# A change to a kernel

A Trainium2 kernel in raw Bass. Each change is traced through the code before it is run; then its result is given, and at the end why.

## The inputs

From the reference program:

~~~python
kernel_name = 'mk_gnn_preln_d4_gnn_r16_25f08c'
~~~

The reference program's inputs, by name, type and shape:

~~~text
x: float32 [6250, 256]
src: int32 [100000]
dst: int32 [100000]
edge_attr_128: float32 [100000, 128]
edge_type_16: int32 [100000]
edge_weight: float32 [100000]
node_vec1: float32 [6250, 1]
node_vec1_n2: float32 [6250, 1]
L0_gnn_weight: float32 [256, 256]
L0_gnn_b: float32 [256]
L1_gnn_z_in: float32 [512, 256]
L1_gnn_z_out: float32 [512, 256]
L1_gnn_W_cent: float32 [1, 256]
L1_gnn_b_cent: float32 [256]
L1_gnn_W_vor: float32 [1, 256]
L1_gnn_b_vor: float32 [256]
L1_gnn_W_sum: float32 [128, 256]
L1_gnn_b_sum: float32 [256]
L2_gnn_wq: float32 [256, 256]
L2_gnn_bq: float32 [256]
L2_gnn_wk: float32 [256, 256]
L2_gnn_bk: float32 [256]
L2_gnn_wv: float32 [256, 256]
L2_gnn_bv: float32 [256]
L2_gnn_ws: float32 [256, 256]
L2_gnn_bs: float32 [256]
L2_gnn_we: float32 [1, 1]
L2_gnn_be: float32 [1]
L2_gnn_g1: float32 [256]
L2_gnn_b1: float32 [256]
L2_gnn_g2: float32 [256]
L2_gnn_b2: float32 [256]
L2_gnn_w_ff1: float32 [256, 512]
L2_gnn_b_ff1: float32 [512]
L2_gnn_w_ff2: float32 [512, 256]
L2_gnn_b_ff2: float32 [256]
L3_gnn_relvectors: float32 [16, 256]
L3_gnn_w_ih: float32 [768, 256]
L3_gnn_w_hh: float32 [768, 256]
L3_gnn_b_ih: float32 [768]
L3_gnn_b_hh: float32 [768]
~~~

## The kernel

This version passes the check below. Parts that the changes do not touch are left out, as marked.

~~~python
from contextlib import ExitStack
import concourse.bass as bass
from concourse import mybir
F32 = mybir.dt.float32
BF16 = mybir.dt.bfloat16
I32 = mybir.dt.int32
U16 = mybir.dt.uint16
ALU = mybir.AluOpType
ACT = mybir.ActivationFunctionType
AX = mybir.AxisListType
SP_E, PE_E, DVE_E, ACT_E = (mybir.EngineType.SP, mybir.EngineType.PE, mybir.EngineType.DVE,
                             mybir.EngineType.Activation)
P = 128
NODES, D = 6250, 256
# ... lines 15 to 23 left out
UNROLL = 8
# ... lines 25 to 27 left out
TILES = -(-(-(-EDGES // P) + BLOCKS) // (2 * UNROLL)) * 2 * UNROLL
# ... lines 29 to 39 left out
DW = D + 16
TURN_BLOCKS = 6
ROUNDS = [len(range(k, BLOCKS, TURN_BLOCKS)) for k in range(TURN_BLOCKS)]
RELS = 16
# ... lines 44 to 64 left out
def in_turns(eng, count, unroll, *steps, begin=None, peeled=1):
# ... lines 66 to 81 left out
    straight(range(turns * unroll, count + max(lag for lag, _ in steps)))
def woven(eng, *steps, nodes=(), once=None, begin=None):
# ... lines 84 to 86 left out
    lag = max(l for l, _ in steps) if steps else 0
    far = max((pos for pos, _ in nodes), default=0)
# ... lines 89 to 130 left out
def build(nc, A, OUT):
    with ExitStack() as whole:
        def sem(name):
            return nc.alloc_semaphore(name=name)
        def sb(ctx, name, shape, dt=F32):
            return ctx.enter_context(nc.sbuf_tensor(name, shape, dt))
        def ps(ctx, name, shape, dt=F32):
            bank = ctx.enter_context(nc.psum_tensor(name, [P, BANK // mybir.dt.size(dt)], dt))
            n = 1
            for s in shape[1:]:
                n *= s
            if len(shape) == 2:
                return bank[0:shape[0], 0:n]
            return bank[0:shape[0], 0:n].rearrange("p (a b) -> p a b", a=shape[1])
# ... lines 145 to 162 left out
        env = dict(nc=nc, A=A, OUT=OUT, c=c, sb=sb, ps=ps, sem=sem, h0_rows=h0_rows, dram=dram,
# ... lines 164 to 177 left out
def prepare(env):
    nc, A, c, sb, ps, sem = (env[k] for k in ("nc", "A", "c", "sb", "ps", "sem"))
# ... lines 180 to 196 left out
    with nc.cleanup_on_exit(), ExitStack() as ctx:
# ... lines 198 to 267 left out
        p_total = ps(ctx, "p_total", [P, BLOCKS])
        p_base = ps(ctx, "p_base", [P, BLOCKS])
        p_deg = ps(ctx, "p_deg", [P, BLOCKS])
        p_fall = ps(ctx, "p_fall", [P, 1])
        p_win = ps(ctx, "p_win", [P, 4, P])
# ... lines 273 to 301 left out
        with nc.Block() as block:
            @block.sync
            def _(sp):
# ... lines 305 to 355 left out
                row = table_rows["db"][0:TILES, :].rearrange("t o -> o t")
                sp.dma_start(c["dblk"][:, PAD:PAD + TILES], row).then_inc(dblk_loaded, 16)
# ... lines 358 to 370 left out
            def _(gp):
# ... lines 372 to 457 left out
            def _(ac):
                def complete(turn):
                    for h in range(2):
# ... lines 461 to 464 left out
                        nc.scalar.activation(pos_slot[:, ks], pos["src"][:, bass.ds(step, HALF)], ACT.Copy).then_inc(act, 1)
                        nc.scalar.activation(rec[:, ks, SRC:DST], meta[:, bass.ds(step, HALF), SRC_M:DST_M], ACT.Copy).then_inc(act, 1)
                        nc.scalar.activation(rec[:, ks, DST].bitcast(I32), meta[:, bass.ds(step, HALF), DST_M], ACT.Copy).then_inc(act, 1)
                        ac.wait_ge(act, turn * 6 + h * 3 + 3)
                        ac.nop().then_inc(rec_ready, 1)
                def normalise(i):
                    nc.scalar.activation(H[:, bass.ds(i, 1), :], X[:, bass.ds(i, 1), :], ACT.Relu,
                                         bias=nmr[:, bass.ds(i, 1)], scale=rstd[:, bass.ds(i, 1)]).then_inc(h0_ready, 1)
                ac.wait_ge(hi_ready, 1)
                junk = cum[:].bitcast(BF16).rearrange("p (a t) -> p a t", a=2)
                def sign_sum(i, k, opening, g):
                    if not opening or k >= 2:
                        ac.wait_ge(act_counted, i - 1)
                    nc.scalar.activation(junk[:, k % 2, :], hi[:], ACT.Sign, bias=edge[:, bass.ds(i + 1, 1)], scale=-1.0,
# ... lines 479 to 493 left out
            def _(pe):
# ... lines 495 to 520 left out
            def _(ve):
# ... lines 522 to 683 left out
                for _ in range(FILLERS):
# ... lines 685 to 697 left out
def sources_and_layers_0_1(env):
    nc, A, c, sb, ps, sem = (env[k] for k in ("nc", "A", "c", "sb", "ps", "sem"))
    acc = env["nodes"]
    R, H = SLOT, UNROLL
# ... lines 702 to 710 left out
    with nc.cleanup_on_exit(), ExitStack() as ctx:
        rec = sb(ctx, "s_rec", [P, R, REC])
        row = sb(ctx, "s_row", [P, R, D])
# ... lines 714 to 751 left out
        sums = [ps(ctx, f"s_sums{k}", [P, 512]) for k in range(BANKS)]
        p_t = ps(ctx, "p_t", [P, DC + 1, P])
        p_o = ps(ctx, "p_o", [P, 2 * D])
        p_g = ps(ctx, "p_g", [P, 2 * D])
        p_q = ps(ctx, "p_q", [P, D + 1])
# ... lines 757 to 760 left out
        summed, block_added = sem("s_summed"), sem("s_added")
# ... lines 762 to 765 left out
        S = {n: sem("n_" + n) for n in names}
# ... lines 767 to 776 left out
        def ranked(q, engine):
            _, (b,) = nc.values_load_multi_w_load_instructions(
# ... lines 779 to 785 left out
        with nc.Block() as block:
            @block.sync
            def _(sp):
# ... lines 789 to 797 left out
                def load_firsts(i, k):
                    if k % 4 == 0 and not (isinstance(i, int) and i >= TILES):
                        _, firsts[:] = nc.values_load_multi_w_load_instructions(
                            start[0:1, bass.ds(i, 4)], engines=(SP_E,), min_val=0, max_val=EDGES,
                            skip_runtime_bounds_check_because=START_RANGE)
                def load_records(i, k, opening, g):
                    if not opening or k >= R:
                        sp.wait_ge(summed, i - R + 1)
# ... lines 806 to 846 left out
            def _(gp):
                def gather(i, k, opening, g):
                    own_wait(gp, rec_in[k % R], turn_of(k, g) * 16 + 16)
                    gp.indirect_dma_start(out=row[:, k % R, :], out_offset=None, in_=env["h0_rows"],
# ... lines 851 to 872 left out
            def _(pe):
                def sum_rows(i, k, opening, g):
# ... lines 875 to 879 left out
                    nc.tensor.matmul(bank[:, 0:D], hotw[:, k % H, :], row[:, k % R, :], start=True, stop=True)
                    nc.tensor.matmul(bank[:, D:NW], hot[:, k % H, :], rec[:, k % R, 0:ED + 1],
                                     start=True, stop=True).then_inc(summed, 1)
# ... lines 883 to 893 left out
                def multiply_weights():
# ... lines 895 to 901 left out
                    for j in range(DC):
                        last = nc.tensor.matmul(p_q, bqs[:, j, :], wkT[:, j, :], start=j == 0, stop=j == DC - 1)
# ... lines 904 to 938 left out
                def h2_times_qk(q, k, first):
# ... lines 940 to 942 left out
                    for j in range(DC):
                        last = nc.tensor.matmul(p_q, turned_h[:, j, :], qk[:, j, :], start=j == 0, stop=j == DC - 1)
# ... lines 945 to 951 left out
            def _(ac):
                def copy_weights(n):
                    t, k = (wqT, wkT)[n // DC], n % DC
                    def step():
                        ac.wait_ge(S["w_turned"], n + 1)
                        nc.scalar.activation(t[:, :, k * P:(k + 1) * P], p_t[:, 0:DC, :], ACT.Copy).then_inc(S["w_copied"], 1)
                    return step
                def copy_product():
                    ac.wait_ge(S["w_turned"], 2 * DC + 3)
                    for k, t in enumerate((p_o, p_g)):
                        nc.scalar.activation(qk[:, k, :], t[:, 0:D + 1], ACT.Copy, scale=SCALE).then_inc(S["w_copied"], 1)
                    nc.scalar.activation(qkb[:], p_q, ACT.Copy, scale=SCALE).then_inc(S["w_copied"], 1)
                def stage(q, k, first):
# ... lines 965 to 972 left out
                    nc.scalar.activation(staged[:], at(acc, b), ACT.Copy).then_inc(S["staged"], 1)
# ... lines 974 to 979 left out
                    nc.scalar.activation(vec[:], vecs[:, bass.ds(b * P, P)], ACT.Copy).then_inc(S["vec_in"], 1)
                    nc.scalar.activation(deg[:, 0:1], indeg[:, bass.ds(b, 1)], ACT.Copy).then_inc(S["indeg_in"], 1)
                def copy_turned(q, k, first):
# ... lines 983 to 985 left out
                    nc.scalar.activation(turned[:], p_t, ACT.Copy).then_inc(S["copied"], 1)
# ... lines 987 to 991 left out
                def norm_x1(q, k, first):
# ... lines 993 to 995 left out
                    nc.scalar.activation(h1[:], xv[:, k, :], ACT.Relu, bias=nmr[:, 0, :], scale=rstd[:, 0, :]).then_inc(S["h1_ready"], 1)
                def norm_x2(q, k, first):
# ... lines 998 to 1001 left out
                    nc.scalar.activation(h2[:], xv[:, k, :], ACT.Relu, bias=nmr[:, 1, :], scale=rstd[:, 1, :]).then_inc(S["h2_ready"], 1)
                def copy_h2(q, k, first):
# ... lines 1004 to 1007 left out
                    nc.scalar.activation(turned_h[:], p_t[:, 0:DC, :], ACT.Copy).then_inc(S["h2_copied"], 1)
# ... lines 1009 to 1013 left out
            def _(ve):
# ... lines 1015 to 1027 left out
                def load_blocks(i, k):
                    if k % H == 0:
                        _, blocks[:] = nc.values_load_multi_w_load_instructions(
                            blk[0:1, bass.ds(i + (PAD - LAG), H)], engines=(DVE_E,), min_val=0, max_val=BLOCKS - 1,
                            skip_runtime_bounds_check_because=BLOCK_RANGE)
                def hots(i, k, opening, g):
                    ve.wait_ge(rec_in[k % R], turn_of(k, g) * 16 + 16)
                    if not opening or k >= H:
                        ve.wait_ge(summed, i - H + 1)
# ... lines 1037 to 1042 left out
                def add(i, k, opening, g):
                    b = blocks[(k + LAG) % H]
                    ve.wait_ge(summed, i + 1)
# ... lines 1046 to 1088 left out
                    ve.wait_ge(S["terms_ready"], q + 1)
                    nc.vector.tensor_tensor(xv[:, k, :], xv[:, k, :], added[:], ALU.add).then_inc(S["x2_ready"], 1)
                def statistics(m, ready):
                    def step(q, k, first):
                        own_wait(ve, S[ready], q + 1)
                        nc.vector.bn_stats(st[:, m, :], xv[:, k, :]).then_inc(stated[m], 1)
                    return step
                def average(m):
                    def step(q, k, first):
                        if not first:
                            ve.wait_ge(with_eps[m], q)
                            ve.wait_ge(scaled[m], q)
                        own_wait(ve, stated[m], q + 1)
                        nc.vector.bn_aggr(mv[:, m, :], st[:, m, :]).then_inc(averaged[m], 1)
                    return step
                def add_eps(m):
                    def step(q, k, first):
                        ve.wait_ge(averaged[m], q + 1)
                        if not first:
                            ve.wait_ge(rooted[m], q)
                        nc.vector.tensor_scalar(vare[:, m, :], mv[:, m, 1:2], EPS, None, ALU.add).then_inc(with_eps[m], 1)
                    return step
                def shift(m):
                    def step(q, k, first):
                        ve.wait_ge(rooted[m], q + 1)
                        ve.wait_ge(averaged[m], q + 1)
                        if not first:
                            ve.wait_ge(S["h1_ready" if m == 0 else "h2_ready"], q)
                        nc.vector.tensor_scalar(nmr[:, m, :], mv[:, m, 0:1], rstd[:, m, :], -1.0,
                                                ALU.mult, ALU.mult).then_inc(scaled[m], 1)
                    return step
                def make_q(q, k, first):
                    b = ranked(q, DVE_E)
                    ve.wait_ge(S["h2_qk"], q + 1)
                    if first:
                        ve.wait_ge(S["w_copied"], 2 * DC + 3)
                    ve.wait_ge(S["staged"], q + 1)
                    nc.vector.tensor_tensor(at(acc, b)[:, 0:D + 1], p_q, qkb[:], ALU.add).then_inc(S["q_ready"], 1)
                woven(ve, (LAG, add), (1, weigh), (0, hots), once={24: [key_bias]}, begin=load_blocks,
                      nodes=[(DVE_LEAD + p, s) for p, s in (
                          (QUERY, make_q), (SHIFT2, shift(1)), (EPS2, add_eps(1)), (AVG2, average(1)), (STAT2, statistics(1, "x2_ready")),
                          (X2, make_x2), (H1, add_h1), (SHIFT1, shift(0)), (G2, add_gate(1, "gate_added1", "terms_ready")),
                          (G1, add_gate(0, "z_added", "gate_added1")), (Z2, add_z(1, "z_added1", "z_added")),
                          (Z1, add_z(0, "edge_terms", "z_added1")), (EPS1, add_eps(0)), (AVG1, average(0)), (STAT1, statistics(0, "x1_ready")),
                          (X1, make_x1), (DEGREE, out_degree))])
def attention(env):
    nc, A, c, sb, ps, sem = (env[k] for k in ("nc", "A", "c", "sb", "ps", "sem"))
    query, acc = env["nodes"], env["sums"]
    R = 4 * UNROLL
    F = 2 * UNROLL
    Q = 4
    RW = D + 2
# ... lines 1141 to 1149 stand in the diff
        return g * (R // Q) + (k // Q)
    def aligned(lag):
        return -(-lag // Q) * Q
    with nc.cleanup_on_exit(), ExitStack() as ctx:
        idx = sb(ctx, "a_idx", [P, R], I32)
        row = sb(ctx, "a_row", [P, R, RW])
# ... lines 1156 to 1162 stand in the diff
        m = sb(ctx, "a_m", [P, Q + TILES])
        reset = sb(ctx, "a_reset", [P, TILES], BF16)
        drop = sb(ctx, "a_drop", [P, F])
# ... lines 1166 to 1175 stand in the diff
        row_in = [sem(f"a_row_in{k}") for k in range(R)]
        locs_in = [sem(f"a_locs_in{k}") for k in range(2)]
        filled = sem("a_filled")
        with nc.Block() as block:
            @block.sync
            def _(sp):
                sp.dma_start(web[:, 0:1], A["L2_gnn_we"].broadcast_to([P, 1])).then_inc(S["loaded"], 16)
                sp.dma_start(web[:, 1:2], A["L2_gnn_be"].rearrange("(a b) -> a b", a=1).broadcast_to([P, 1])
                             ).then_inc(S["loaded"], 16)
                sp.dma_start(m[:, 0:TILES].bitcast(I32), env["table_rows"]["db"][0:TILES, :].rearrange("t o -> o t")
                             .broadcast_to([P, TILES])).then_inc(S["blocks"], 16)
                sp.wait_ge(S["loaded"], 32)
                sp.wait_ge(S["blocks"], 16)
                def load_locs(i, k, opening, g):
                    if k % Q:
                        return
                    if not opening or k >= 2 * Q:
                        sp.wait_ge(S["hotT_ready"], group(k, g) - 1)
                    sp.dma_start(locs[:, k // Q % 2, :], env["dloc_rows"][bass.ds(i, Q), :].rearrange("(a t) n -> a (t n)", a=1)
                                 .broadcast_to([P, Q * P])).then_inc(locs_in[k // Q % 2], 16)
                in_turns(sp, TILES, R, (0, load_locs))
            @block.gpsimd
            def _(gp):
                nc.gpsimd.memset(row[:, :, D:D + 1], 1.0).then_inc(S["ones"], 1)
                def gather(i, k, opening, g):
                    if k % Q == 0:
                        own_wait(gp, S["idx_ready"], group(k, g) + 1)
                    if not opening:
                        own_wait(gp, S["summed"], i - R + 1)
                    gp.indirect_dma_start(out=row[:, k, 0:D], out_offset=None, in_=env["h2_rows"],
                                          in_offset=bass.IndirectOffsetOnAxis(ap=idx[:, k:k + 1], axis=0)
                                          ).then_inc(row_in[k], 16)
                in_turns(gp, TILES, R, (0, gather))
            @block.scalar
            def _(ac):
                ac.wait_ge(S["loaded"], 32)
                def indices(i, k, opening, g):
                    if k % Q:
                        return
                    if not opening:
                        ac.wait_ge(S["dotted"], i - (R - Q))
                    nc.scalar.activation(idx[:, k:k + Q], c["dsrc"][:, bass.ds(i, Q)], ACT.Copy).then_inc(S["idx_ready"], 1)
                def edge_weights(i, k, opening, g):
                    if k % Q:
                        return
                    nc.scalar.activation(row[:, k:k + Q, D + 1], c["dwgt"][:, bass.ds(i, Q)], ACT.Identity,
                                         scale=web[:, 0:1], bias=web[:, 1:2]).then_inc(S["ew_ready"], 1)
                def make_far(i, k, opening, g):
                    if not opening or k >= Q:
                        ac.wait_ge(S["masked"], i - Q + 1)
                    nc.scalar.activation(far[:, k % Q, :], c["iota"][:], ACT.Square, bias=c["dloc"][:, bass.ds(i, 1)],
                                         scale=-1.0).then_inc(S["far_ready"], 1)
                def mask(i, k, opening, g):
                    ac.wait_ge(S["far_ready"], i + 1)
                    ac.wait_ge(S["dotted"], i + 1)
                    if not opening or k >= F:
                        ac.wait_ge(S["summed"], i - F + 1)
                    nc.scalar.activation(masked[:, k % F, :], far[:, k % Q, :], ACT.Identity, scale=-FAR,
                                         bias=score[:, k % F:k % F + 1]).then_inc(S["masked"], 1)
                def fades(i, k, opening, g):
                    if not whole(k):
                        return
                    f = k % F
                    ac.wait_ge(S["capped"], group(k, g) + 1)
                    nc.scalar.activation(fade[:, f - (Q - 1):f + 1], drop[:, f - (Q - 1):f + 1], ACT.Exp).then_inc(S["faded"], 1)
                def negate(i, k, opening, g):
                    if not whole(k):
                        return
                    f = k % F
                    ac.wait_ge(S["looked_up"], i + 1)
                    nc.scalar.activation(mneg[:, f - (Q - 1):f + 1], p_l, ACT.Copy, scale=-1.0).then_inc(S["m_negated"], 1)
                def parts(i, k, opening, g):
                    if k % Q == 0:
                        ac.wait_ge(S["m_negated"], group(k, g) + 1)
                    ac.wait_ge(S["mask_turned"], i + 1)
                    nc.scalar.activation(masked[:, k % F, :], masked[:, k % F, :], ACT.Exp,
                                         bias=mneg[:, k % F:k % F + 1]).then_inc(S["part_ready"], 1)
                in_turns(ac, TILES, R, (AHEAD + NEGATE, negate), (AHEAD + PART, parts),
                         (AHEAD + MASK, mask), (AHEAD + FADE, fades), (AHEAD + FAR_A, make_far), (0, indices), (0, edge_weights))
            @block.tensor
            def _(pe):
                pe.wait_ge(S["ones"], 1)
                blocks = []
                def load_blocks(n, k):
                    if k % F == 0 and not (isinstance(n, int) and n >= TILES + ASK):
                        _, blocks[:] = nc.values_load_multi_w_load_instructions(
                            c["dblk"][0:1, bass.ds(n + (PAD - aligned(ASK)), F + Q)],
                            engines=(PE_E,), min_val=0, max_val=BLOCKS - 1,
                            skip_runtime_bounds_check_because=BLOCK_RANGE)
# ... lines 1265 to 1274 stand in the diff
                    if k % Q == 0 and (not opening or k >= 2 * Q):
                        pe.wait_ge(S["maxed"], group(k, g) - 1)
                    nc.tensor.transpose(p_m[k // Q % 2][:, k % Q, :], masked[:, k % F, :], c["ident"][:]).then_inc(S["mask_turned"], 1)
                def look_up(i, k, opening, g):
                    if k % Q == 0:
                        pe.wait_ge(S["running"], group(k, g) + 1)
                        if not opening or k >= Q:
                            pe.wait_ge(S["m_negated"], group(k, g))
                    nc.tensor.matmul(p_l[:, k % Q:k % Q + 1], hotT[:, k % F, :], m[:, bass.ds(i + Q, 1)],
                                     start=True, stop=True).then_inc(S["looked_up"], 1)
                def sum_rows(i, k, opening, g):
                    pe.wait_ge(S["part_ready"], i + 1)
# ... lines 1287 to 1299 stand in the diff
                nc.vector.memset(reset[:, 0:1], 0.0).then_inc(S["begun"], 1)
                ve.wait_ge(S["blocks"], 16)
                blk = m[:, 0:TILES].bitcast(I32)
                nc.vector.tensor_tensor(reset[:, 1:TILES], blk[:, 1:TILES], blk[:, 0:TILES - 1], ALU.not_equal
                                        ).then_inc(S["begun"], 1)
                ve.wait_ge(S["begun"], 4)
                nc.vector.tensor_scalar(reset[:], reset[:], RESET, None, ALU.mult).then_inc(S["begun"], 1)
                nc.vector.memset(m[:, 0:Q], LOWEST).then_inc(S["begun"], 1)
                ve.wait_ge(S["begun"], 6)
                blocks = []
                def load_blocks(n, k):
                    if k % F == 0 and not (isinstance(n, int) and n >= TILES + ADD):
                        _, blocks[:] = nc.values_load_multi_w_load_instructions(
                            c["dblk"][0:1, bass.ds(n + (PAD - aligned(ADD)), F + Q)],
                            engines=(DVE_E,), min_val=0, max_val=BLOCKS - 1,
                            skip_runtime_bounds_check_because=BLOCK_RANGE)
                def make_hot(i, k, opening, g):
                    if k % Q == 0:
                        ve.wait_ge(locs_in[k // Q % 2], g * (R // Q * 8) + (k // (2 * Q) * 16 + 16))
                        if not opening or k >= F:
                            ve.wait_ge(S["looked_up"], i - F + Q)
                        nc.vector.tensor_scalar(hotT[:, k % F:k % F + Q, :].rearrange("p a n -> p (a n)"), locs[:, k // Q % 2, :],
                                                c["pidx"][:, 0:1], None, ALU.is_equal).then_inc(S["hotT_ready"], 1)
                def dots(i, k, opening, g):
                    if k % Q == 0:
                        ve.wait_ge(S["ew_ready"], group(k, g) + 1)
                    ve.wait_ge(S["asked"], i + 1)
# ... lines 1327 to 1333 stand in the diff
                    return slice(k % F - (Q - 1), k % F + 1)
                def maxima(i, k, opening, g):
                    if whole(k):
                        ve.wait_ge(S["mask_turned"], i + 1)
                        nc.vector.tensor_reduce(tmax[:, mine(k)], p_m[k // Q % 2], AX.X, ALU.max).then_inc(S["maxed"], 1)
                def running_maximum(i, k, opening, g):
                    if whole(k):
                        ve.wait_ge(S["maxed"], group(k, g) + 1)
                        nc.vector.tensor_tensor_scan(m[:, bass.ds(i + 1, Q)], reset[:, bass.ds(i - (Q - 1), Q)], tmax[:, mine(k)],
                                                     m[:, bass.ds(i, 1)], ALU.add, ALU.max).then_inc(S["running"], 1)
                def drops(i, k, opening, g):
                    if whole(k):
                        ve.wait_ge(S["running"], group(k, g) + 1)
                        nc.vector.tensor_tensor(drop[:, mine(k)], m[:, bass.ds(i, Q)], m[:, bass.ds(i + 1, Q)], ALU.subtract
                                                ).then_inc(S["dropped"], 1)
                def caps(i, k, opening, g):
                    if whole(k):
                        ve.wait_ge(S["dropped"], group(k, g) + 1)
                        nc.vector.tensor_scalar(drop[:, mine(k)], drop[:, mine(k)], 0.0, None, ALU.min).then_inc(S["capped"], 1)
                def add(i, k, opening, g):
                    b = blocks[(k + ADD) % F + aligned(ADD) - ADD]
                    ve.wait_ge(S["summed"], i + 1)
                    if k % Q == 0:
# ... lines 1357 to 1363 stand in the diff
def layer_2(env):
    nc, A, c, sb, ps, sem = (env[k] for k in ("nc", "A", "c", "sb", "ps", "sem"))
    sums = env["sums"]
    val = env["nodes"]
    TB = TURN_BLOCKS
    F = 2 * D
    FC = F // P
    STAGE, TURN, COPY, PROJECT, RES1, SCALE1, NORM1, Y, TURN_Y, COPY_Y, FF_IN, HIDDEN, FF_OUT, RES2, SCALE2, NORM2, \
        X3, SCALE3, H3 = range(19)
    PEELED = -(-(H3 + TB) // TB)
    AHEAD = 3
    with nc.cleanup_on_exit(), ExitStack() as ctx:
        wv = sb(ctx, "e_wv", [P, DC, D])
        ws = sb(ctx, "e_ws", [P, DC, D])
        w1 = sb(ctx, "e_w1", [P, DC, F])
        w2 = sb(ctx, "e_w2", [P, FC, D])
        b_ff1 = sb(ctx, "b_ff1_cols", [P, FC])
        vec = {n: sb(ctx, "e_" + n, [P, D]) for n in ("bv", "bs", "g1", "b1", "g2", "b2", "b_ff2")}
        hin = sb(ctx, "e_hin", [P, TB, D])
        hin_t = sb(ctx, "e_hin_t", [P, TB, DC, P])
        xin = sb(ctx, "e_xin", [P, TB, D])
        staged = sb(ctx, "e_staged", [P, 2, D])
        turned = sb(ctx, "e_turned", [P, 2, DC, P])
        biased = sb(ctx, "e_biased", [P, 2, D])
        norm1 = sb(ctx, "e_norm1", [P, 2, D])
        y = sb(ctx, "e_y", [P, 2, D])
        turned_y = sb(ctx, "e_turned_y", [P, 2, DC, P])
        hid = sb(ctx, "e_hid", [P, 2, FC, P])
        norm2 = sb(ctx, "e_norm2", [P, 2, D])
        h3 = sb(ctx, "e_h3", [P, TB, D])
        half = sb(ctx, "e_half", [P, 1])
        inv, coef = (sb(ctx, "e_" + n, [P, BLOCKS]) for n in ("inv", "coef"))
        st, mv, rstd, nmr = (sb(ctx, "e_" + n, [P, 3, TB, w]) for n, w in (("st", 6), ("mv", 2), ("rstd", 1), ("nmr", 1)))
        p_t = ps(ctx, "e_p_t", [P, DC, P])
        p_ty = ps(ctx, "e_p_ty", [P, DC, P])
        p_o = [ps(ctx, f"e_p_o{k}", [P, D]) for k in range(2)]
        p_f = [ps(ctx, f"e_p_f{k}", [P, FC, P]) for k in range(2)]
        p_y = [ps(ctx, f"e_p_y{k}", [P, D]) for k in range(2)]
        names = ("loaded", "half", "inv_ready", "staged", "turned", "copied", "projected", "biased", "res1", "res1_done",
                 "norm1", "y_scaled", "y_ready", "y_biased", "y_turned", "y_copied", "hid_in", "hid_ready",
                 "ffn", "res2", "norm2", "x3_scaled", "x3_biased", "x3_ready", "h3_ready", "coef1")
        S = {n: sem("e_" + n) for n in names}
        stated, averaged, with_eps, rooted, scaled = ([sem(f"e_{n}{m}") for m in range(3)]
                                                      for n in ("stated", "averaged", "with_eps", "rooted", "scaled"))
        h2_in = [sem(f"e_h2_in{k}") for k in range(TB)]
        x2_in = [sem(f"e_x2_in{k}") for k in range(TB)]
        h2t_in = [sem(f"e_h2t_in{k}") for k in range(TB)]
        h3_stored = [sem(f"e_h3_stored{k}") for k in range(TB)]
        LOADS = 5 + len(vec)
        def row(name):
            return A[name].rearrange("(a d) -> a d", a=1)
        def kchunks(ap):
# ... lines 1416 to 1420 left out
        with nc.Block() as block:
            @block.sync
            def _(sp):
# ... lines 1424 to 1427 left out
                for n, t in vec.items():
                    sp.dma_start(t[:], row("L2_gnn_" + n).broadcast_to([P, D])).then_inc(S["loaded"], 16)
# ... lines 1430 to 1449 left out
            def _(gp):
# ... lines 1451 to 1458 left out
                def scale(m):
# ... lines 1460 to 1468 left out
                in_turns(gp, BLOCKS, TB, (SCALE3, scale(2)), (SCALE2, scale(1)), (SCALE1, scale(0)), (PROJECT, add_bs),
                         peeled=PEELED)
            @block.tensor
            def _(pe):
# ... lines 1473 to 1516 left out
            def _(ac):
                ac.wait_ge(S["inv_ready"], 2)
                def stage(i, k, opening, g):
                    if not opening or k >= 2:
                        ac.wait_ge(S["turned"], i - 1)
                    nc.scalar.activation(staged[:, k % 2, :], flat(sums[:, blk(i), 0:D]), ACT.Copy,
                                         scale=inv[:, blk(i)]).then_inc(S["staged"], 1)
                def copy_rows(i, k, opening, g):
# ... lines 1525 to 1527 left out
                    nc.scalar.activation(turned[:, k % 2, :, :], p_t, ACT.Copy).then_inc(S["copied"], 1)
                def normalise(m, slots, used, out):
                    def step(i, k, opening, g):
# ... lines 1531 to 1533 left out
                        nc.scalar.activation(slots[:, k % 2, :], flat(val[:, blk(i), 0:D]), ACT.Identity,
                                             bias=nmr[:, m, k, :], scale=rstd[:, m, k, :]).then_inc(S[out], 1)
                    return step
                def copy_y(i, k, opening, g):
# ... lines 1538 to 1540 left out
                    nc.scalar.activation(turned_y[:, k % 2, :, :], p_ty, ACT.Copy).then_inc(S["y_copied"], 1)
# ... lines 1542 to 1548 left out
                def norm_x3(i, k, opening, g):
# ... lines 1550 to 1552 left out
                    nc.scalar.activation(h3[:, k, :], flat(val[:, blk(i), 0:D]), ACT.Relu, bias=nmr[:, 2, k, :],
                                         scale=rstd[:, 2, k, :]).then_inc(S["h3_ready"], 1)
# ... lines 1555 to 1558 left out
            def _(ve):
# ... lines 1560 to 1615 left out
def relations_and_layer_3(env):
    nc, A, c, sb, ps, sem = (env[k] for k in ("nc", "A", "c", "sb", "ps", "sem"))
    sums, x3, out = env["sums"], env["nodes"], env["OUT"]
    R, H = SLOT, UNROLL
# ... lines 1620 to 1622 left out
    RW = RELS + 1
    STAGE, TURN, COPY, RZ, N, SIGMOID, CAND, TANH, STATE = 3, 5, 6, 7, 12, 13, 15, 17, 19
    with nc.cleanup_on_exit(), ExitStack() as ctx:
        idx = sb(ctx, "r_idx", [P, 2 * R], I32)
        row = sb(ctx, "r_row", [P, R, DW])
# ... lines 1628 to 1631 left out
        relw = sb(ctx, "g_relw", [RW, G])
# ... lines 1633 to 1637 left out
        typT = sb(ctx, "g_typT", [RW, P])
# ... lines 1639 to 1642 left out
        p_s = [ps(ctx, f"r_p_s{k}", [P, DW]) for k in range(4)]
        p_t = ps(ctx, "g_p_t", [P, 2 * DC, P])
        p_y = ps(ctx, "g_p_y", [RELS, P])
        p_rz = ps(ctx, "g_p_rz", [P, 2 * D])
        p_n = ps(ctx, "g_p_n", [P, 2 * D])
        names = ("idx_ready", "hot_ready", "summed", "added", "cleared", "loaded", "ones", "w_turned", "w_copied",
                 "bias", "bias_in", "staged", "turned", "copied", "rz_in", "n_in", "rz_ready", "cand1", "cand2",
                 "cand_in", "new_ready", "s1", "s2", "s3", "done", "rest_stored")
        S = {n: sem("g_" + n) for n in names}
# ... lines 1652 to 1656 left out
        def ranked(q, engine):
            _, (b,) = nc.values_load_multi_w_load_instructions(
# ... lines 1659 to 1664 left out
        with nc.Block() as block:
            @block.sync
            def _(sp):
# ... lines 1668 to 1679 left out
                sp.dma_start(relw[RELS:RW, :], b_ih[:]).then_inc(S["bias_in"], 16)
# ... lines 1681 to 1695 left out
            def _(gp):
                nc.gpsimd.memset(typT[:], 1.0).then_inc(S["ones"], 1)
                def gather(i, k, opening, g):
                    if k % 4 == 0:
                        own_wait(gp, S["idx_ready"], g * (WOVEN // 4) + (k // 4 + 1))
                    if not opening or k >= R:
                        own_wait(gp, S["summed"], i - R + 1)
                    gp.indirect_dma_start(out=row[:, k % R, 0:D], out_offset=None, in_=env["h3_rows"],
# ... lines 1704 to 1707 left out
            def _(pe):
# ... lines 1709 to 1731 left out
                def sum_rows(i, k, opening, g):
# ... lines 1733 to 1736 left out
                    nc.tensor.matmul(p_s[k % 4], hot[:, k % H, :], row[:, k % R, :], start=True, stop=True).then_inc(S["summed"], 1)
# ... lines 1738 to 1778 left out
                      nodes=[(TURN, turn)] + [(RZ + m, reset_update(m)) for m in range(2 * DC + 1)]
                      + [(N + m, candidate_sums(m)) for m in range(3)])
            @block.scalar
            def _(ac):
                def indices(i, k, opening, g):
                    if k % 4:
                        return
                    if not opening:
                        for j in range(k, k + 4):
                            ac.wait_ge(row_in[j % R], g * 32 + (j // R - 1) * 16)
                    nc.scalar.activation(idx[:, k:k + 4], c["dsrc"][:, bass.ds(i, 4)], ACT.Copy).then_inc(S["idx_ready"], 1)
                def copy_weights(n):
                    w, r = divmod(n, G // P // 2)
                    def step():
                        ac.wait_ge(S["w_turned"], n + 1)
                        nc.scalar.activation(wT[("ih", "hh")[w]][:, :, 2 * r * P:(2 * r + 2) * P],
                                             p_t.rearrange("p (j q) n -> p j (q n)", j=DC), ACT.Copy).then_inc(S["w_copied"], 1)
                    return step
                def copy_relations():
                    ac.wait_ge(S["w_turned"], 7)
                    nc.scalar.activation(relT[:], p_t[:, 0:DC, 0:RELS], ACT.Copy).then_inc(S["w_copied"], 1)
                def copy_projected():
                    ac.wait_ge(S["w_turned"], 9)
                    nc.scalar.activation(relw[0:RELS, 0:2 * D], p_rz[0:RELS, :], ACT.Copy).then_inc(S["w_copied"], 1)
                    nc.scalar.activation(relw[0:RELS, 2 * D:G], p_n[0:RELS, 0:D], ACT.Copy).then_inc(S["w_copied"], 1)
                def stage(q, k, first):
                    b = ranked(q, ACT_E)
                    ac.wait_ge(S["added"], q * SLOT + SLOT * FIRST)
                    if not first:
                        ac.wait_ge(S["turned"], q)
                    nc.scalar.activation(staged[:], at(sums, b), ACT.Copy).then_inc(S["staged"], 1)
                def copy_turned(q, k, first):
                    ac.wait_ge(S["turned"], q + 1)
                    if first:
                        ac.wait_ge(S["ones"], 1)
                    else:
                        ac.wait_ge(S["n_in"], q)
                    nc.scalar.activation(turned[:], p_t, ACT.Copy).then_inc(S["copied"], 1)
                    nc.scalar.activation(typT[0:RELS, :], p_y, ACT.Copy).then_inc(S["copied"], 1)
                def sigmoids(q, k, first):
                    ac.wait_ge(S["rz_in"], q + 1)
                    if not first:
                        ac.wait_ge(S["done"], q)
                    nc.scalar.activation(rz[:], p_rz, ACT.Sigmoid).then_inc(S["rz_ready"], 1)
                def candidate(q, k, first):
                    ac.wait_ge(S["cand_in"], q + 1)
                    if not first:
                        ac.wait_ge(S["done"], q)
                    nc.scalar.activation(new[:], cand[:], ACT.Tanh).then_inc(S["new_ready"], 1)
                once = {AHEAD + 9 + 4 * n: [copy_weights(n)] for n in range(6)}
                once[AHEAD + 37], once[AHEAD + 41] = [copy_relations], [copy_projected]
                woven(ac, (0, indices), once=once,
                      nodes=[(AHEAD + TANH, candidate), (AHEAD + SIGMOID, sigmoids), (AHEAD + COPY, copy_turned),
# ... lines 1832 to 1838 stand in the diff
                blocks = []
                def load_blocks(i, k):
                    if k % H == 0:
                        _, blocks[:] = nc.values_load_multi_w_load_instructions(
                            c["dblk"][0:1, bass.ds(i + (PAD - LAG), H)], engines=(DVE_E,), min_val=0, max_val=BLOCKS - 1,
                            skip_runtime_bounds_check_because=BLOCK_RANGE)
                def hots(i, k, opening, g):
                    if not opening or k >= H:
                        ve.wait_ge(S["summed"], i - H + 1)
                    nc.vector.tensor_scalar(hot[:, k % H, :], c["iota"][:], c["dloc"][:, bass.ds(i, 1)], None,
                                            ALU.is_equal).then_inc(S["hot_ready"], 1)
                    if not opening or k >= R:
                        ve.wait_ge(S["summed"], i - R + 1)
                    nc.vector.tensor_scalar(row[:, k % R, D:DW], c["iota"][:, 0:RELS], c["dtyp"][:, bass.ds(i, 1)], None,
                                            ALU.is_equal).then_inc(S["hot_ready"], 1)
                def add(i, k, opening, g):
                    b = blocks[(k + LAG) % H]
                    ve.wait_ge(S["summed"], i + 1)
                    ve.wait_ge(S["added"], i)
                    s = at(sums, b)
                    nc.vector.tensor_tensor(s, s, p_s[k % 4], ALU.add).then_inc(S["added"], 1)
                def biases():
                    ve.wait_ge(S["loaded"], 16 * 8)
                    nc.vector.tensor_tensor(b_ih[:, 0:2 * D], b_ih[:, 0:2 * D], b_hh[:, 0:2 * D], ALU.add).then_inc(S["bias"], 1)
                def candidate_in(q, k, first):
                    ve.wait_ge(S["n_in"], q + 1)
                    if not first:
                        ve.wait_ge(S["new_ready"], q)
                    nc.vector.tensor_tensor(cand[:], p_n[:, D:2 * D], b_hn[:], ALU.add).then_inc(S["cand1"], 1)
                    ve.wait_ge(S["cand1"], q + 1)
                    ve.wait_ge(S["rz_ready"], q + 1)
                    nc.vector.tensor_tensor(cand[:], cand[:], rz[:, 0:D], ALU.mult).then_inc(S["cand2"], 1)
                    ve.wait_ge(S["cand2"], q + 1)
                    nc.vector.tensor_tensor(cand[:], cand[:], p_n[:, 0:D], ALU.add).then_inc(S["cand_in"], 1)
                def state(q, k, first):
                    v = at(x3[:, :, 0:D], ranked(q, DVE_E))
                    ve.wait_ge(S["new_ready"], q + 1)
                    nc.vector.tensor_tensor(step_h[:], hin[:, k, :], new[:], ALU.subtract).then_inc(S["s1"], 1)
                    ve.wait_ge(S["s1"], q + 1)
                    nc.vector.tensor_tensor(step_h[:], step_h[:], rz[:, D:2 * D], ALU.mult).then_inc(S["s2"], 1)
                    ve.wait_ge(S["s2"], q + 1)
                    nc.vector.tensor_tensor(step_h[:], step_h[:], new[:], ALU.add).then_inc(S["s3"], 1)
                    ve.wait_ge(S["s3"], q + 1)
                    nc.vector.tensor_tensor(v, step_h[:], v, ALU.add).then_inc(S["done"], 1)
                woven(ve, (LAG, add), (0, hots), nodes=[(STATE, state), (CAND, candidate_in)], once={6: [biases]},
                      begin=load_blocks)
_OUT_SHAPE = (NODES, D)
def kernel(**inputs):
    import numpy as np
    import concourse.bacc as bacc
    from concourse.bass_utils import run_bass_kernel_spmd
    nc = bacc.Bacc("TRN2", target_bir_lowering=False, num_devices=1)
    arrays, A = {}, {}
    for name, value in inputs.items():
        a = np.ascontiguousarray(value)
        arrays["in_" + name] = a
        A[name] = nc.dram_tensor("in_" + name, a.shape, mybir.dt.from_np(a.dtype), kind="ExternalInput").ap()
# ... lines 1896 to 1899 left out
~~~

## The check

Each version is built for the chip and then run in the instruction-level simulator with its race detector on. The run must end, and the outputs must be finite and agree with the reference within bounds. A version can fail by a data race, a semaphore race, a deadlock, NaN or inf, wrong values, a read of memory that it has not written, or a refusal by the build. The simulator fills memory that was never written with NaN and refuses most reads of bytes that still belong to an earlier tile.

## Change 1, to the kernel above

~~~diff
--- before.py
+++ after.py
@@ -1141,9 +1141,10 @@
     FAR = 2.0 ** 101
     RESET = -2e38
     LOWEST = -1e30
-    ASK, FAR_A, DOT, MASK, MASK_T, MAX, RUN, DROP, CAP, FADE = 2, 2, 3, 4, 5, 6, 7, 8, 9, 10
-    LOOK, NEGATE, PART, SUM, ADD = 11, 12, 16, 17, 18
+    ASK, FAR_A, DOT, MASK, MASK_T, MAX, RUN, DROP, CAP, FADE = 2, 3, 4, 5, 6, 7, 8, 9, 10, 11
+    LOOK, NEGATE, PART, SUM, ADD = 12, 13, 17, 18, 20
     AHEAD = 4
+    QS = 4
     def whole(k):
         return k % Q == Q - 1
     def group(k, g):
@@ -1156,7 +1157,7 @@
         far = sb(ctx, "a_far", [P, Q, P])
         locs = sb(ctx, "a_locs", [P, 2, Q * P])
         hotT = sb(ctx, "a_hotT", [P, F, P])
-        prod = sb(ctx, "a_prod", [P, 2, RW])
+        prod = sb(ctx, "a_prod", [P, QS, RW])
         score = sb(ctx, "a_score", [P, F])
         masked = sb(ctx, "a_masked", [P, F, P])
         tmax = sb(ctx, "a_tmax", [P, F])
@@ -1166,10 +1167,10 @@
         fade = sb(ctx, "a_fade", [P, F])
         mneg = sb(ctx, "a_mneg", [P, F])
         web = sb(ctx, "a_web", [P, 2])
-        p_q = [ps(ctx, f"a_p_q{k}", [P, RW]) for k in range(2)]
+        p_q = [ps(ctx, f"a_p_q{k}", [P, RW]) for k in range(QS)]
         p_m = [ps(ctx, f"a_p_m{k}", [P, Q, P]) for k in range(2)]
-        p_l = ps(ctx, "a_p_l", [P, Q])
-        p_s = [ps(ctx, f"a_p_s{k}", [P, D + 1]) for k in range(2)]
+        p_s = [ps(ctx, f"a_p_s{k}", [P, D + 1 + k * Q]) for k in range(2)]
+        p_l = p_s[1][:, D + 1:D + 1 + Q]
         names = ("loaded", "ones", "begun", "blocks", "idx_ready", "ew_ready", "far_ready", "hotT_ready", "asked", "dotted", "masked", "mask_turned", "maxed", "running", "dropped", "capped",
                  "faded", "looked_up", "m_negated", "part_ready", "summed", "added")
         S = {n: sem("a_" + n) for n in names}
@@ -1265,10 +1266,10 @@
                 def ask(i, k, opening, g):
                     if k % Q == 0:
                         pe.wait_ge(S["hotT_ready"], group(k, g) + 1)
-                    if not opening or k >= 2:
-                        pe.wait_ge(S["dotted"], i - 1)
+                    if not opening or k >= QS:
+                        pe.wait_ge(S["dotted"], i - QS + 1)
                     b = blocks[(k + ASK) % F + aligned(ASK) - ASK]
-                    nc.tensor.matmul(p_q[k % 2], hotT[:, k % F, :], query[:, bass.ds(b, 1), 0:RW].rearrange("p a d -> p (a d)"),
+                    nc.tensor.matmul(p_q[k % QS], hotT[:, k % F, :], query[:, bass.ds(b, 1), 0:RW].rearrange("p a d -> p (a d)"),
                                      start=True, stop=True).then_inc(S["asked"], 1)
                 def turn_masked(i, k, opening, g):
                     pe.wait_ge(S["masked"], i + 1)
@@ -1287,13 +1288,13 @@
                     pe.wait_ge(row_in[k], g * 16 + 16)
                     if not opening or k >= 2:
                         pe.wait_ge(S["added"], i - 1)
-                    nc.tensor.matmul(p_s[k % 2], masked[:, k % F, :], row[:, k, 0:D + 1], start=True, stop=True).then_inc(S["summed"], 1)
+                    nc.tensor.matmul(p_s[k % 2][:, 0:D + 1], masked[:, k % F, :], row[:, k, 0:D + 1], start=True, stop=True).then_inc(S["summed"], 1)
                 pe.wait_ge(S["begun"], 6)
                 in_turns(pe, TILES, R, (ASK, ask), (SUM, sum_rows), (MASK_T, turn_masked), (LOOK, look_up),
                          begin=load_blocks)
             @block.vector
             def _(ve):
-                for _ in range(38):
+                for _ in range(42):
                     ve.nop().then_inc(filled, 1)
                 nc.vector.memset(query[:, :, D + 1:D + 2], 1.0).then_inc(S["begun"], 1)
                 nc.vector.memset(acc[:], 0.0).then_inc(S["begun"], 1)
@@ -1327,7 +1328,7 @@
                     ve.wait_ge(row_in[k], g * 16 + 16)
                     if not opening or k >= F:
                         ve.wait_ge(S["masked"], i - F + 1)
-                    nc.vector.tensor_tensor_reduce(out=prod[:, k % 2, :], in0=p_q[k % 2], in1=row[:, k, :], scale=1.0,
+                    nc.vector.tensor_tensor_reduce(out=prod[:, k % QS, :], in0=p_q[k % QS], in1=row[:, k, :], scale=1.0,
                                                    scalar=0.0, op0=ALU.mult, op1=ALU.add,
                                                    accum_out=score[:, k % F:k % F + 1]).then_inc(S["dotted"], 1)
                 def mine(k):
@@ -1357,7 +1358,7 @@
                         ve.wait_ge(S["faded"], group(k, g) + 1)
                     ve.wait_ge(S["added"], i)
                     s = acc[:, bass.ds(b, 1), 0:D + 1].rearrange("p a d -> p (a d)")
-                    nc.vector.scalar_tensor_tensor(out=s, in0=s, scalar=fade[:, k % F:k % F + 1], in1=p_s[k % 2],
+                    nc.vector.scalar_tensor_tensor(out=s, in0=s, scalar=fade[:, k % F:k % F + 1], in1=p_s[k % 2][:, 0:D + 1],
                                                    op0=ALU.mult, op1=ALU.add).then_inc(S["added"], 1)
                 in_turns(ve, TILES, R, (RUN, running_maximum), (DOT, dots), (DROP, drops), (ADD, add), (CAP, caps), (MAX, maxima),
                          (0, make_hot), begin=load_blocks)
@@ -1832,7 +1833,7 @@
                              (AHEAD + STAGE, stage)])
             @block.vector
             def _(ve):
-                for _ in range(26):
+                for _ in range(24):
                     ve.nop().then_inc(filled, 1)
                 nc.vector.memset(sums[:], 0.0).then_inc(S["cleared"], 1)
                 ve.wait_ge(S["cleared"], 1)
~~~

### Trace

1. Hunks, in order.
 - Lags: FAR_A 3, DOT 4, MASK 5, MASK_T 6, MAX 7, RUN 8, DROP 9, CAP 10, FADE 11, LOOK 12, NEGATE 13, PART 17, SUM 18, ADD 20; `QS = 4`.
 - `prod` goes from 2 slots to 4 in SBUF.
 - `p_q` goes from 2 banks to 4. `p_s[1]` becomes 261 columns, and `p_l` becomes its columns 257 to 260.
 - `ask` uses `k % QS` and waits `dotted >= i - 3`.
 - `sum_rows` writes `p_s[k % 2][:, 0:D + 1]`.
 - Vector fillers go from 38 to 42.
 - `dots` uses `k % QS` for `prod` and `p_q`.
 - `add` reads `p_s[k % 2][:, 0:D + 1]`.
 - Fillers in the relations phase go from 26 to 24.

2. PSUM space. `ps` takes one whole bank per call. The old count is 2 + 2 + 1 + 2 = 7; the new count is 4 + 2 + 2 = 8. `relations_and_layer_3` also holds 4 + 4 = 8, so no bank is held outside the phases. `p_s[1]` needs 261 * 4 = 1044 bytes of 2048. `prod` grows by 2 * 258 * 4 = 2064 bytes; the SBUF total cannot be formed from the printed lines. Space in PSUM closes.

3. `p_q` reuse. Tile 4 writes bank 0 after `dotted >= 1`, so `dots(0)` has read it. Tile 35 (k = 3, second turn) waits for 32, which covers tile 31, the last user of slot 3. The last tile has the same distance of 4. R = 32 is a multiple of 4, so slots continue across turns. `dots` waits `asked >= i + 1`. This closes.

4. Block indices. `aligned(20)` is 20, so `add` reads `blocks[(k + 20) % 16]`, and the load starts at `n + PAD - 20`. For tile 0, n = 20 and the load was at n = 16: entry 4 is column PAD - 4 + 4 = PAD. Previously `aligned(18)` was also 20 with + 2. For tile 12, n = 32 is a fresh load, and entry 0 is PAD + 12. The final load is at n = TILES + 16, as before, since both 18 and 20 exceed 16. This closes.

5. Could the new lags deadlock? Take i divisible by 4 in mid run.
 - `make_hot(i)` at Vector step i needs `looked_up >= i - 12`; `look_up(i - 13)` is PE step i - 1. That step's `ask(i - 3)` needs `dotted >= i - 6`, given by `dots(i - 7)` at Vector step i - 3. Its `sum_rows(i - 19)` needs `added >= i - 20`, given by `add(i - 21)` at Vector step i - 1.
 - `look_up(i)` at PE step i + 12 needs the running maximum of its group at Vector step i + 11, which needs `maxima(i + 3)` at i + 10 and `turn_masked(i + 3)` at PE step i + 9.
 - The same `look_up` needs `m_negated` of the previous group, at Scalar step i + 16. Scalar's earlier `mask(i + 6)` needs `dotted >= i + 7`, from Vector step i + 10, whose `ask(i + 6)` is PE step i + 8. It also needs `summed >= i - 9`, from PE step i + 8.
 - `parts(i - 19)` at Scalar step i + 2 has `mask(i - 8)` before it, satisfied by Vector step i - 4.
 No cycle appears. The drained end only loses producers already past.

6. Windows of 16 and 4.
 - `make_far(s - 7)` waits `masked >= s - 10`, and Scalar has issued `mask(s - 10)` by then.
 - `mask` waits `summed >= i - 15` for its slot.
 - `drops(i)` at Vector step i + 9 overwrites values read by the fades of tile i - 16; `add(i - 19)` at step i + 1 already waited on those.
 - `fades(i)` waits for caps at step i + 10. By then `add(i - 10)` has waited `added >= i - 10`, so the old fade values have been read.
 - `prod` has more slots than before.
 These close.

7. Accumulation bits in the shared bank. By the Trainium skill's PSUM page, a first matmul clears the written bits of the whole bank but leaves the data. Every matmul into `p_s[1]` and `p_l` has `start=True, stop=True`, and none adds to an earlier one. A `sum_rows` between a look-up and its `negate` leaves the four `p_l` values intact, so the values are right by bytes.

8. Is the shared bank itself ordered between engines? The three parties are `sum_rows` and `look_up` (PE writes), `add` for odd tiles (Vector read), and `negate` (Scalar read). PE step n runs `ask(n-2)`, `sum_rows(n-18)`, `turn_masked(n-6)`, `look_up(n-12)`.
 Take n = 39: `ask(37)` waits `dotted >= 34`, `sum_rows(21)` writes `p_s[1]` and raises `summed` to 22, `turn_masked(33)` waits `masked >= 34`, and `look_up(27)` (k = 27, 27 % 4 = 3) waits on nothing and writes column 260 of `p_s[1]`.
 Meanwhile `add(21)` starts at `summed >= 22` and reads `p_s[1]`, columns 0 to 256, in the same bank on all partitions.

9. Does some earlier wait order `look_up(27)` after `add(21)`? `dotted >= 34` comes from `dots(33)` at Vector step 37; `add(21)` is at Vector step 41. `masked >= 34` derives from the same dot. `sum_rows(21)` waits only `added >= 20`. The next wait covering `added >= 22` is in `sum_rows(23)`, at PE step 41. Conversely, `add(21)` waits for `summed`, not for `looked_up >= 28`. Its neighbour `make_hot` at step 40 waits `looked_up >= 28` before it; step 41's `add(21)` follows, so this pair is ordered through Vector's queue and the wait.

10. That correction calls for the following look-ups. `look_up(28)` at PE step 40 needs `running >= 8`, produced by `running_maximum(31)` at Vector step 39, before `add(21)`, and `m_negated >= 7`. `look_up(29)` at PE step 41 follows `sum_rows(23)`, so it is ordered. For `look_up(28)`, `ask(38)` waits `dotted >= 35` (step 38), `turn_masked(34)` waits `masked >= 35`, and `sum_rows(22)` waits `added >= 21`, which is `add(20)`. Nothing there waits for `add(21)`, and `add(21)` waits only for `looked_up >= 28`, one short of 29. The pair is unordered.

11. The Scalar read. `negate(27)` runs after `looked_up >= 28` and reads `p_l`. `sum_rows(23)` at PE step 41 writes the same bank and waits `part_ready >= 24` and `added >= 22`; parts of tile 23 need only `m_negated >= 6`, while `negate(27)` gives 7. `look_up(28)` at PE step 40 waited for 7, so that pair is ordered. But `negate(27)` against Vector's `add(21)` has no wait between them either: both read the one bank.

12. Weighing. The Trainium skill's PSUM page says accesses of two engines to one bank and quadrant at the same time collide even at disjoint columns, reads included, and that ordering must be by bank. Slots, indices, lags and bytes are sound. The fault is `p_l = p_s[1][:, D + 1:D + 1 + Q]`: `look_up(28)` and `negate(27)` share a bank with `add(21)`, with nothing ordering them. The bytes are disjoint, so it shows only if bank conflicts are judged and the accesses are found to overlap. The forecast is a PSUM bank conflict, with a pass as the alternative.

Verdict before the run: it fails with a data race (chance of passing: 42 in 100).

### Result

The version failed with a data race.

~~~text
PsumBankConflict: PSUM bank conflict (core 0): DVE READ(a_p_s1) and the earlier PE WRITE(a_p_s1) both use PSUM bank 7, partitions 0-31, and nothing orders them: the earlier instruction is PE instruction #3129 and engine DVE is only synchronized with PE instructions through #3125.
Prior Instruction I-13120 :  PE Matmult wait:S[a_m_negated]>=2 out=[dt.float32@a_p_s1_set+257:[[512, 128], [1, 1]]] in=[dt.float32@a_m_set+12:[[836, 128], [1, 1]], dt.float32@a_hotT_set+1024:[[2048, 128], [1, 128]]] start_tensor_calc=True stop_tensor_calc=True tile_size=(128, 128) tile_position=(0, 0)  update:S[a_looked_up]++1
Current Instruction I-14575 : DVE TensorScalarPtr out=[dt.float32@sums_set:R[DVE_tmp_14573][[13328, 128], [1, 257]]] in=[dt.float32@sums_set:R[DVE_tmp_14573][[13328, 128], [1, 257]], dt.float32@a_fade_set+1:[[16, 128], [1, 1]], dt.float32@a_p_s1_set:[[512, 128], [1, 257]]] op0=AluOpType.mult reverse0=False op1=AluOpType.add reverse1=False apply_transpose=False is_tensor_scalar_addr=False is_scalar_tensor_tensor=True is_tensor_tensor_scan=False negate_second_output=False  update:S[a_added]++1
~~~

## Trying a fix

Step 10 found it. The message's PE write is `look_up(8)` (`a_m` column 12, `a_m_negated` >= 2), its DVE read `add(1)` (`a_fade` column 1): the same pair seven tiles apart. `p_l` needs a bank of its own, so `p_s` keeps one.

~~~diff
--- before.py
+++ after.py
@@ -1170,6 +1170,6 @@
         p_q = [ps(ctx, f"a_p_q{k}", [P, RW]) for k in range(QS)]
         p_m = [ps(ctx, f"a_p_m{k}", [P, Q, P]) for k in range(2)]
-        p_s = [ps(ctx, f"a_p_s{k}", [P, D + 1 + k * Q]) for k in range(2)]
-        p_l = p_s[1][:, D + 1:D + 1 + Q]
+        p_l = ps(ctx, "a_p_l", [P, Q])
+        p_s = ps(ctx, "a_p_s", [P, D + 1])
         names = ("loaded", "ones", "begun", "blocks", "idx_ready", "ew_ready", "far_ready", "hotT_ready", "asked", "dotted", "masked", "mask_turned", "maxed", "running", "dropped", "capped",
                  "faded", "looked_up", "m_negated", "part_ready", "summed", "added")
@@ -1287,7 +1287,7 @@
                     pe.wait_ge(S["part_ready"], i + 1)
                     pe.wait_ge(row_in[k], g * 16 + 16)
-                    if not opening or k >= 2:
-                        pe.wait_ge(S["added"], i - 1)
-                    nc.tensor.matmul(p_s[k % 2][:, 0:D + 1], masked[:, k % F, :], row[:, k, 0:D + 1], start=True, stop=True).then_inc(S["summed"], 1)
+                    if not opening or k >= 1:
+                        pe.wait_ge(S["added"], i)
+                    nc.tensor.matmul(p_s, masked[:, k % F, :], row[:, k, 0:D + 1], start=True, stop=True).then_inc(S["summed"], 1)
                 pe.wait_ge(S["begun"], 6)
                 in_turns(pe, TILES, R, (ASK, ask), (SUM, sum_rows), (MASK_T, turn_masked), (LOOK, look_up),
@@ -1359,5 +1359,5 @@
                     ve.wait_ge(S["added"], i)
                     s = acc[:, bass.ds(b, 1), 0:D + 1].rearrange("p a d -> p (a d)")
-                    nc.vector.scalar_tensor_tensor(out=s, in0=s, scalar=fade[:, k % F:k % F + 1], in1=p_s[k % 2][:, 0:D + 1],
+                    nc.vector.scalar_tensor_tensor(out=s, in0=s, scalar=fade[:, k % F:k % F + 1], in1=p_s,
                                                    op0=ALU.mult, op1=ALU.add).then_inc(S["added"], 1)
                 in_turns(ve, TILES, R, (RUN, running_maximum), (DOT, dots), (DROP, drops), (ADD, add), (CAP, caps), (MAX, maxima),
~~~

Banks are 4 + 2 + 1 + 1 = 8. `p_l` is ordered by `looked_up` and `m_negated`, `p_s` by `summed` and `added`. The new risk is a deadlock: `sum_rows(i)` at PE step i + 18 waits for `add(i - 1)` at Vector step i + 19. The asks and turned masks needed up to there are in PE steps up to i + 17, so no cycle appears. A fault hidden in left-out lines remains possible, but a pass is likely. Chance of passing: 85 in 100.

The patched version passed the check.

The run confirms that eight banks build, that no deadlock arises and that the reported conflict is gone; the patched version was not run on a chip. The patch cures the fault: `p_l` shares no bank, and `added >= i` guards the one `p_s`. It keeps four `p_q` slots and the new lags, and gives up the overlap of `sum_rows(i + 1)` with `add(i)`. Going back to two `p_q` banks would also free the space. The forecast's step positions rest on the left-out body of `in_turns`.

## Why change 1 failed

The deciding rule is in the message: two engines on one PSUM bank and the same partitions, with nothing ordering them. The PSUM page agrees: guard by bank and quadrant, disjoint columns included. Before the change a separate `a_p_l` bank protected these lines. A chip could be harmed: by that page, overlapping accesses raise `PSUM_COLLISION` and colliding reads mostly get wrong data.

The trace in hindsight. Step 10 decided it. Its `looked_up >= 28`, "one short of 29", matches the gap in the message, which gives Vector as synchronized through #3125, one PE step before #3129.

Step 12 is false in "it shows only if bank conflicts are judged and the accesses are found to overlap": the message needs only that "nothing orders them", not an overlap in time.

Step 9 rightly withdrew the suspicion of step 8. The step positions in steps 5 to 11 rest on the left-out body of `in_turns`; #3125 and #3129, four apart, support them for PE.

The second pair, `negate(27)` against `add(21)`, was not tested alone; the patched version lacks it because `p_l` has its own bank.

To carry over. When a PSUM tile is moved into unused columns of another tile's bank, check every pair of accesses from different engines to that bank and the same 32-partition quadrant for an order in one direction, by a wait or a chain of waits and queue order, disjoint columns and reads included, since the old waits covered each tile alone.
